# Order of waits, rank products and transposes in the tensor engine's turn_rows step

A Trainium2 kernel in raw Bass, reviewed for correctness before it was run.

## The reference

~~~python
import numpy as np
import jax
import jax.numpy as jnp
def _softmax(x, axis=-1):
    return jax.nn.softmax(x, axis=axis)
def _gelu(x):
    return jax.nn.gelu(x, approximate=True)
def _silu(x):
    return jax.nn.silu(x)
def _sigmoid(x):
    return jax.nn.sigmoid(x)
def _layernorm(x, axis=-1, eps=1e-05):
    m = jnp.mean(x, axis=axis, keepdims=True)
    v = jnp.var(x, axis=axis, keepdims=True)
    return (x - m) / jnp.sqrt(v + eps)
def _scatter_add(tgt, idx, src, axis=0):
    return tgt.at[idx].add(src)
def _segment_sum(src, seg, n):
    return jax.ops.segment_sum(src, seg, n)
kernel_name = 'mk_flamingo_gated_d1_seqx_r8_b4b61e'
def setup_inputs(seed: int=0):
    np.random.seed(seed)
    _w = jnp.asarray
    def _rec_inputs():
        import jax
        import jax.numpy as jnp
        _rk = jax.random.key(seed)
        x = 2.818e-05 + 1 * jax.random.normal(jax.random.fold_in(_rk, 1), (16, 128, 128), jnp.float32)
        _lenS = 128 - jax.random.randint(jax.random.fold_in(_rk, 7), (16,), 0, max(1, 128 // 4) + 1, jnp.int32)
        _lenS2 = 128 - jax.random.randint(jax.random.fold_in(_rk, 8), (16,), 0, max(1, 128 // 4) + 1, jnp.int32)
        _ctx_2048P = jax.random.normal(jax.random.fold_in(_rk, 11), (16, 16, 256), jnp.float32)
        _ctx_2048c = jax.random.dirichlet(jax.random.fold_in(_rk, 511), 0.3 * jnp.ones((16,), jnp.float32), (16, 128))
        _ctx_2048t = jnp.einsum('bsk,bkd->bsd', _ctx_2048c, _ctx_2048P)
        _ctx_2048t = _ctx_2048t * jax.lax.rsqrt(jnp.mean(jnp.square(_ctx_2048t)) + 1e-12) * 0.953939
        ctx_2048 = -0.000125008 + 0.999885 * (_ctx_2048t + 0.3 * jax.random.normal(jax.random.fold_in(_rk, 611), (16, 128, 256), jnp.float32))
        _validS = jnp.arange(128)[None, :] < _lenS[:, None]
        _validS2 = jnp.arange(128)[None, :] < _lenS2[:, None]
        _causal = jnp.tril(jnp.ones((128, 128), dtype=bool))
        mask_BxS2_fk1 = jnp.where(jnp.broadcast_to(_validS2[:, :], (16, 128)), 1.0, 0.0).astype(jnp.float32)
        _g = jax.random.normal(jax.random.fold_in(_rk, 9001), (2, 1), jnp.float32)
        _g = jnp.sign(_g) * jnp.maximum(jnp.abs(_g), 1.0) + (_g == 0) * 1.0
        g_xattn = _g[0]
        g_ffn = _g[1]
        return (x, ctx_2048, mask_BxS2_fk1, g_xattn, g_ffn)
    x, ctx_2048, mask_BxS2_fk1, g_xattn, g_ffn = _rec_inputs()
    def _L0_xattn_setup():
        import jax, jax.numpy as jnp
        import numpy as np
        B, S, T = (32, 64, 64)
        SRC_SIZE, TGT_SIZE, OUT_SIZE, NUM_HEAD = (256, 128, 128, 8)
        HEAD_DIM = OUT_SIZE // NUM_HEAD
        key = jax.random.key(seed)
        ks = jax.random.split(key, 12)
        src = jax.random.normal(ks[0], (B, S, SRC_SIZE), dtype=jnp.float32)
        tgt = jax.random.normal(ks[1], (B, T, TGT_SIZE), dtype=jnp.float32)
        src_mask = (jax.random.uniform(ks[2], (B, S)) > 0.3).astype(jnp.float32)
        src_mask = src_mask.at[:, 0].set(1.0)
        tgt_mask = (jax.random.uniform(ks[3], (B, T)) > 0.3).astype(jnp.float32)
        tgt_mask = tgt_mask.at[:, 0].set(1.0)
        def lin(k, out_f, in_f):
            return jax.random.normal(k, (out_f, in_f), dtype=jnp.float32) / np.sqrt(in_f)
        W_src = lin(ks[4], 2 * OUT_SIZE, SRC_SIZE)
        b_src = jnp.zeros((2 * OUT_SIZE,), jnp.float32)
        W_tgt = lin(ks[5], OUT_SIZE, TGT_SIZE)
        b_tgt = jnp.zeros((OUT_SIZE,), jnp.float32)
        W_out = lin(ks[6], OUT_SIZE, OUT_SIZE + TGT_SIZE)
        b_out = jnp.zeros((OUT_SIZE,), jnp.float32)
        return {'src': src, 'tgt': tgt, 'src_mask': src_mask, 'tgt_mask': tgt_mask, 'W_src': W_src, 'b_src': b_src, 'W_tgt': W_tgt, 'b_tgt': b_tgt, 'W_out': W_out, 'b_out': b_out}
    _L0_xattn_all = _L0_xattn_setup()
    _L0_xattn_in = {k: v for k, v in _L0_xattn_all.items() if k in ('W_src', 'b_src', 'W_tgt', 'b_tgt', 'W_out', 'b_out')}
    del _L0_xattn_all
    def _L0_ffn_setup():
        import jax, jax.numpy as jnp
        import numpy as np
        TOP_K = 2
        ROUTE_SCALE = 1.0
        EPS = 1e-20
        key = jax.random.key(seed)
        ks = jax.random.split(key, 8)
        dim, hid, E, X = (128, 352, 8, 1)
        std = 0.02
        x = jax.random.normal(ks[0], (2, 256, dim), dtype=jnp.float32)
        w1 = jax.random.normal(ks[1], (E, hid, dim), dtype=jnp.float32) * std
        w2 = jax.random.normal(ks[2], (E, dim, hid), dtype=jnp.float32) * std
        w3 = jax.random.normal(ks[3], (E, hid, dim), dtype=jnp.float32) * std
        new_w1 = jax.random.normal(ks[4], (X, hid, dim), dtype=jnp.float32) * std
        new_w2 = jnp.zeros((X, dim, hid), dtype=jnp.float32)
        new_w3 = jax.random.normal(ks[5], (X, hid, dim), dtype=jnp.float32) * std
        gate_weight = jax.random.normal(ks[6], (E, dim), dtype=jnp.float32) * std
        new_gate_weight = jax.random.normal(ks[7], (X, dim), dtype=jnp.float32) * std
        gate_bias = jnp.zeros((X,), dtype=jnp.float32)
        return dict(x=x, w1=w1, w2=w2, w3=w3, new_w1=new_w1, new_w2=new_w2, new_w3=new_w3, gate_weight=gate_weight, new_gate_weight=new_gate_weight, gate_bias=gate_bias)
    _L0_ffn_all = _L0_ffn_setup()
    _L0_ffn_in = {k: v for k, v in _L0_ffn_all.items() if k in ('w1', 'w2', 'w3', 'new_w1', 'new_w2', 'new_w3', 'gate_weight', 'new_gate_weight', 'gate_bias')}
    del _L0_ffn_all
    return {'x': x, 'ctx_2048': ctx_2048, 'mask_BxS2_fk1': mask_BxS2_fk1, 'g_xattn': g_xattn, 'g_ffn': g_ffn, 'L0_xattn_W_src': _L0_xattn_in['W_src'], 'L0_xattn_b_src': _L0_xattn_in['b_src'], 'L0_xattn_W_tgt': _L0_xattn_in['W_tgt'], 'L0_xattn_b_tgt': _L0_xattn_in['b_tgt'], 'L0_xattn_W_out': _L0_xattn_in['W_out'], 'L0_xattn_b_out': _L0_xattn_in['b_out'], 'L0_ffn_w1': _L0_ffn_in['w1'], 'L0_ffn_w2': _L0_ffn_in['w2'], 'L0_ffn_w3': _L0_ffn_in['w3'], 'L0_ffn_new_w1': _L0_ffn_in['new_w1'], 'L0_ffn_new_w2': _L0_ffn_in['new_w2'], 'L0_ffn_new_w3': _L0_ffn_in['new_w3'], 'L0_ffn_gate_weight': _L0_ffn_in['gate_weight'], 'L0_ffn_new_gate_weight': _L0_ffn_in['new_gate_weight'], 'L0_ffn_gate_bias': _L0_ffn_in['gate_bias']}
def reference(x, ctx_2048, mask_BxS2_fk1, g_xattn, g_ffn, L0_xattn_W_src, L0_xattn_b_src, L0_xattn_W_tgt, L0_xattn_b_tgt, L0_xattn_W_out, L0_xattn_b_out, L0_ffn_w1, L0_ffn_w2, L0_ffn_w3, L0_ffn_new_w1, L0_ffn_new_w2, L0_ffn_new_w3, L0_ffn_gate_weight, L0_ffn_new_gate_weight, L0_ffn_gate_bias):
    import jax
    import jax.numpy as jnp
    def _L0_xattn_ref(src, tgt, src_mask, tgt_mask, W_src, b_src, W_tgt, b_tgt, W_out, b_out):
        import jax, jax.numpy as jnp
        import numpy as np
        B, S, T = (32, 64, 64)
        SRC_SIZE, TGT_SIZE, OUT_SIZE, NUM_HEAD = (256, 128, 128, 8)
        HEAD_DIM = OUT_SIZE // NUM_HEAD
        b, s, _ = src.shape
        t = tgt.shape[1]
        src_trans = jnp.einsum('bsf,of->bso', src, W_src) + b_src
        tgt_trans = jnp.einsum('btf,of->bto', tgt, W_tgt) + b_tgt
        src_trans = src_trans * src_mask[:, :, None]
        tgt_trans = tgt_trans * tgt_mask[:, :, None]
        src_key, src_val = jnp.split(src_trans, 2, axis=2)
        k = src_key.reshape(b, s, NUM_HEAD, HEAD_DIM)
        v = src_val.reshape(b, s, NUM_HEAD, HEAD_DIM)
        q = tgt_trans.reshape(b, t, NUM_HEAD, HEAD_DIM)
        scores = jnp.einsum('bthd,bshd->bhts', q, k) / np.sqrt(HEAD_DIM)
        scores = jnp.where(src_mask[:, None, None, :] == 0, -jnp.inf, scores)
        attn = jax.nn.softmax(scores, axis=-1)
        tgt_update = jnp.einsum('bhts,bshd->bthd', attn, v).reshape(b, t, OUT_SIZE)
        cat_tgt = jnp.concatenate([tgt, tgt_update], axis=2)
        return jnp.einsum('btf,of->bto', cat_tgt, W_out) + b_out
    def _L0_ffn_ref(x, w1, w2, w3, new_w1, new_w2, new_w3, gate_weight, new_gate_weight, gate_bias):
        import jax, jax.numpy as jnp
        import numpy as np
        TOP_K = 2
        ROUTE_SCALE = 1.0
        EPS = 1e-20
        bs, slen, dim = x.shape
        x_flat = x.reshape(-1, dim)
        ew1 = jnp.concatenate([w1, new_w1], axis=0)
        ew2 = jnp.concatenate([w2, new_w2], axis=0)
        ew3 = jnp.concatenate([w3, new_w3], axis=0)
        gate = jnp.concatenate([gate_weight, new_gate_weight], axis=0)
        e_orig = w1.shape[0]
        e_tot = gate.shape[0]
        bias = jnp.concatenate([jnp.zeros((e_orig,), x.dtype), gate_bias])
        scores = jax.nn.sigmoid((x_flat @ gate.T + bias).astype(jnp.float32))
        top_scores, selected = jax.lax.top_k(scores, TOP_K)
        top_scores = top_scores / (jnp.sum(top_scores, axis=-1, keepdims=True) + EPS)
        top_scores = top_scores * ROUTE_SCALE
        onehot = jax.nn.one_hot(selected, e_tot, dtype=jnp.float32)
        cw = jnp.einsum('tk,tke->te', top_scores, onehot)
        out = jnp.zeros_like(x_flat)
        for e in range(e_tot):
            h = jax.nn.silu(x_flat @ ew1[e].T) * (x_flat @ ew3[e].T)
            out = out + cw[:, e:e + 1] * (h @ ew2[e].T)
        return out.reshape(bs, slen, dim)
    x = x + jnp.tanh(g_xattn[0]) * _L0_xattn_ref(ctx_2048, _layernorm(x, axis=-1), mask_BxS2_fk1, mask_BxS2_fk1, L0_xattn_W_src, L0_xattn_b_src, L0_xattn_W_tgt, L0_xattn_b_tgt, L0_xattn_W_out, L0_xattn_b_out)
    x = x + jnp.tanh(g_ffn[0]) * _L0_ffn_ref(_layernorm(x, axis=-1), L0_ffn_w1, L0_ffn_w2, L0_ffn_w3, L0_ffn_new_w1, L0_ffn_new_w2, L0_ffn_new_w3, L0_ffn_gate_weight, L0_ffn_new_gate_weight, L0_ffn_gate_bias)
    return x
_drawn_inputs = setup_inputs
def setup_inputs(seed=0):
    import zlib
    import numpy as np
    out = dict(_drawn_inputs(seed))
    spreads = {'L0_xattn_b_src': (0.0, 0.1),
     'L0_xattn_b_tgt': (0.0, 0.8),
     'L0_xattn_b_out': (0.0, 0.1),
     'L0_ffn_new_w2': (0.0, 0.8)}
    factors = {'L0_ffn_w1': 8.0,
     'L0_ffn_w2': 8.0,
     'L0_ffn_w3': 8.0,
     'L0_ffn_new_w1': 5.917,
     'L0_ffn_new_w3': 5.871,
     'L0_ffn_gate_weight': 7.78,
     'L0_ffn_new_gate_weight': 6.76}
    for name, (base, spread) in spreads.items():
        noise = np.random.default_rng([zlib.crc32(name.encode()), seed]).standard_normal(out[name].shape)
        drawn = base * np.exp(spread * noise) if base else spread * noise
        out[name] = jnp.asarray(drawn.astype(out[name].dtype))
    for name, factor in factors.items():
        out[name] = (out[name] * factor).astype(out[name].dtype)
    return out
~~~

## The kernel before

This version passed the check below.

Parts that the change does not touch are left out, as marked.

~~~python
from contextlib import ExitStack
import concourse.bass as bass
from concourse import mybir
ALU = mybir.AluOpType
ACT = mybir.ActivationFunctionType
AX = mybir.AxisListType
F32 = mybir.dt.float32
BF16 = mybir.dt.bfloat16
I32 = mybir.dt.int32
F32R = mybir.dt.float32r
P = 128
NB = 16
D = 128
FC = 2
H, HD = 8, 16
HP = 32
UN = 4
NG = NB // UN
GT = UN * P
NE, HID = 9, 352
CH = [0, 128, 224]
NC = len(CH)
KH_POOL, KH_DVE = 1, 2
HH, RH = H // 2, P // 2
NT = 2 * NB + NE - 1
TR = 8
PARTS = [slice(0, 4), slice(4, 8), slice(8, 12), slice(12, 14), slice(14, 16)]
RW = D + 2
C_ID, C_WEIGHT = D, D + 1
CAP = NB * P + P
EARLY = (TR, TR)
TILES = EARLY + (NT - sum(EARLY),)
PACK, SHIFT = TR // 2, NE
NOWHERE = 1 << 20
SCALE = HD ** -0.5
MASKED = -1.0e30
LN_EPS = 1e-5
TOP_EPS = 1e-20
KNEE = 8.0
FLOOR = -88.72
STRETCH = 1024.0
CONSTS = {"ident": P, "head_rows": HH, "experts": NE, "rows_below": P, "first_rows": NE, "first_ids": 2 * UN, "nowhere": 1}
ROW_CONSTS = {"first_tiles": NE, "experts_upto": NE * NE, "tiles": NT, "digits": NT}
ROUNDER = 1.5 * 2.0 ** 23
NCTX, WARM = 3, 24
def build(nc, x, ctxT, mask, maskT, g2, consts, row_consts, w_srcT, b_src, w_tgtT, b_tgt, w_outT, b_out,
          w13T, w2T, gateT, gate_b, x_rows, y_rows, out):
    with ExitStack() as ctx:
        def sb(name, shape, dt=F32):
            return ctx.enter_context(nc.sbuf_tensor(name, shape, dt))
        def ps(name, shape):
            return ctx.enter_context(nc.psum_tensor(name, shape, F32))
        def sem(name):
            return ctx.enter_context(nc.semaphore(name))
# ... lines 55 to 85 left out
        GZ = UN * NE
# ... lines 87 to 115 left out
        with ExitStack() as projections:
            mask_b, ctx_r, xn1, xn1T, kT = (projections.enter_context(nc.sbuf_tensor(n, shape, F32)) for n, shape in (
# ... lines 118 to 148 left out
        pt_a, pt_b, pt_copied, pv, o_copied = sem("pt_a"), sem("pt_b"), sem("pt_copied"), sem("pv"), sem("o_copied")
        o_turned, rdened, normed, ul_turned, ul_copied = (sem(n) for n in ("o_turned", "rdened", "normed", "ul_turned", "ul_copied"))
        o_mm, x2_done, eps_added, var2, rstd2, ln2 = (sem(n) for n in (
            "o_mm", "x2_done", "eps_added", "var2", "rstd2", "ln2"))
        lg_mm, lg_kept, lg_ready, sig_exp, route_chain = (sem(n) for n in (
            "lg_mm", "lg_kept", "lg_ready", "sig_exp", "route_chain"))
# ... lines 155 to 164 left out
        def routed(k, r, at):
            group, rest = divmod(k - at, UN)
            return group if r == at % UN and 0 <= group < NG else None
        def on(k, lag):
            return 0 <= k - lag < NB
        def after(b, n):
# ... lines 171 to 180 left out
        def has(k, lag):
            return not isinstance(k, int) or 0 <= k - lag < NT
        @block.sync
        def _(sp):
# ... lines 185 to 250 left out
        def _(act):
# ... lines 252 to 305 left out
            def step(k, r, i):
                if on(k, 1):
                    b, q = k - 1, (r - 1) % 2
                    if after(b, 2):
# ... lines 310 to 313 left out
                    nc.scalar.copy(probsT[:, q, UN:H, :], pt_ps[:, 1, :, :]).then_inc(pt_copied, 1)
                if on(k, 2) or on(k, 3):
                    turned_back(k)
                if on(k, 0):
                    exps(k, r, 0)
                if on(k, 1):
                    b = k - 1
                    act.wait_ge(pv, b + 1)
                    if after(b, 2):
                        act.wait_ge(o_turned, b - 1)
                    nc.scalar.copy(oT[:, (r - 1) % 2, :, :], ps_a[:, 0:2 * P].rearrange("p (a t) -> p a t", a=2)).then_inc(o_copied, 1)
                if on(k, 0):
                    exps(k, r, 1)
                if k < 2:
                    high(7 + k)
                if routed(k, r, 6) is not None:
                    sigmoid_exps(routed(k, r, 6))
            def sigmoid_exps(g):
# ... lines 332 to 335 left out
            def turned_back(k):
                act.wait_ge(ul_turned, k - 1)
                if k >= 4:
                    act.wait_ge(o_mm, min(k - 3, NB))
                low, high = 0 if on(k, 2) else 1, 2 if on(k, 3) else 1
                nc.scalar.copy(ulT[:, k % 2, low:high, :], ps_b[:, low * P:high * P].rearrange("p (a t) -> p a t", a=high - low)).then_inc(ul_copied, 1)
            turns(step)
            nc.scalar.preload_act_table(ACT.Silu)
            def tile(k, r, i):
                if has(k, 0):
                    act.wait_ge(x_turned, k + 1)
                    if not isinstance(k, int) or k >= 2:
                        act.wait_ge(h3_mm, k - 1)
                    nc.scalar.copy(xg_high[:, r % 2, :], bank[6][:, 0:P]).then_inc(x_high, 1)
                if has(k, 1):
                    t, q = k - 1, (r - 1) % 2
                    act.wait_ge(h1_mm, t + 1)
                    if not isinstance(t, int) or t >= 2:
                        act.wait_ge(hid_done, t - 1)
                    nc.scalar.activation(gated[:, q, :], bank[q][:, 0:HID], ACT.Silu).then_inc(silu_done, 1)
                if has(k, 3):
                    t, place = k - 3, (r - 3) % TR
                    turn = i if r >= 3 else i - 1
                    act.wait_ge(y_mm, t + 1)
                    if not isinstance(k, int) or t >= TR:
                        act.wait_ge(st_y[place], turn * 16)
                    nc.scalar.activation(yt[:, place, :], bank[5][:, 0:D], ACT.Copy, scale=xg[:, place, C_WEIGHT:C_WEIGHT + 1]).then_inc(y_done, 1)
                if has(k, 2):
                    t, q = k - 2, r % 2
                    act.wait_ge(hid_turned, t + 1)
                    if not isinstance(t, int) or t >= 2:
                        act.wait_ge(y_mm, t - 1)
                    nc.scalar.copy(hidT[:, q, :, :], bank[4][:, 0:NC * P].rearrange("p (c t) -> p c t", c=NC)).then_inc(hid_copied, 1)
# ... lines 369 to 378 left out
        def _(pool):
# ... lines 380 to 412 left out
            def step(k, r, i):
                if on(k, 0):
                    if after(k, UN):
                        pool.wait_ge(pv, k - UN + 1)
                    nc.gpsimd.tensor_tensor(v_cur[:, r, :, 0:HD + 1], vals[:, k, :, :], factors[:, k:k + 1, :].to_broadcast([P, H, HD + 1]), ALU.mult).then_inc(v_set, 1)
                if on(k, 3):
                    rstd2_of(k - 3)
                for p in range(UN):
                    if routed(k, r, 2 * UN + 1 + min(p, 2)) is not None:
                        scatter(routed(k, r, 2 * UN + 1 + min(p, 2)), p)
                if on(k, 3):
                    keep(k - 3)
            def keep(b):
                par, place = b // UN % 2, b % UN
                pool.wait_ge(ln2, b + 1)
                nc.gpsimd.tensor_copy(stage[:, par, 1, place, 0:D], stage[:, par, 0, place, 0:D]).then_inc(kept, 1)
            def rstd2_of(b):
# ... lines 430 to 470 left out
        def _(dve):
# ... lines 472 to 541 left out
            LINKS = {"clamp": 1, "keys": 4, "choose": 3, "weigh": 4, "place": 2}
# ... lines 543 to 608 left out
            def unturn(b, q):
# ... lines 610 to 615 left out
                nc.vector.tensor_tensor(upd[:, q, :].rearrange("p (h d) -> p h d", h=H), turned[:, :, 0:HD],
                                        rden[:, q, :].unsqueeze(2).to_broadcast([P, H, HD]), ALU.mult).then_inc(normed, 1)
            def norm2(b):
                q, par, place = b % 2, b // UN % 2, b % UN
# ... lines 620 to 622 left out
                nc.vector.scalar_tensor_tensor(stage[:, par, 0, place, 0:D], xs[:, b, :], mv2[:, q, 0:1], rs2[:, q:q + 1].to_broadcast([P, D]),
                                               ALU.subtract, ALU.mult).then_inc(ln2, 1)
            def logits_of(g):
                dve.wait_ge(lg_mm, g * UN + UN)
# ... lines 627 to 632 left out
            def second(b):
# ... lines 634 to 636 left out
                dve.wait_ge(o_mm, b + 1)
                nc.vector.tensor_tensor(xs[:, b, :], ps_b[:, 2 * P:3 * P], xs[:, b, :], ALU.add).then_inc(x2_done, 1)
                dve.wait_ge(x2_done, b * 2 + 1)
                nc.vector.bn_stats(st2[:, q, :], xs[:, b, :]).then_inc(x2_done, 1)
                dve.wait_ge(x2_done, b * 2 + 2)
                if b >= 2:
                    dve.wait_ge(ln2, b - 1)
                nc.vector.bn_aggr(mv2[:, q, :], st2[:, q, :]).then_inc(var2, 1)
            def step(k, r, i):
                if on(k, 0):
                    maxima(k, r, 0)
                if on(k, 2):
                    unturn(k - 2, r % 2)
                if on(k, 3):
                    norm2(k - 3)
                if on(k, 0):
                    maxima(k, r, 1)
                if 2 + k < NE:
                    low(2 + k)
                if routed(k, r, UN + 3) is not None:
                    make_keys(routed(k, r, UN + 3))
                if routed(k, r, 2 * UN) is not None:
                    weigh(routed(k, r, 2 * UN))
                if k == 3 * UN + 1:
                    table_counts(0)
                if k == 3 * UN + 2:
                    table_rows(0)
                if on(k, 2):
                    dve.wait_ge(o_mm, k - 1)
                    if routed(k, r, UN + 2) is not None:
                        logits_of(routed(k, r, UN + 2))
                    if routed(k, r, 2 * UN) is not None:
                        keep_ranks(routed(k, r, 2 * UN))
                    second(k - 2)
                if routed(k, r, UN + 3) is not None:
                    choose(routed(k, r, UN + 3))
                if routed(k, r, 2 * UN) is not None:
                    place_rows(routed(k, r, 2 * UN))
                    label_rows(routed(k, r, 2 * UN))
                if routed(k, r, UN + 2) is not None:
                    clamp(routed(k, r, UN + 2))
            table_links = [0]
# ... lines 679 to 687 left out
                    dve.wait_ge(ld_row, 16)
                spare = (P - 1) / 2 if n == len(EARLY) else -(P - 1) / 2
                rows = placed[0:1, (n + 1) % 2, UN, :]
                table_link(nc.vector.tensor_scalar(in_tiles[:], rows, spare, 1.0 / P, ALU.add, ALU.mult))
                table_link(nc.vector.scalar_tensor_tensor(tile_count[:], in_tiles[:], ROUNDER, part["first_tiles"][0:1], ALU.add, ALU.subtract))
                table_link(nc.vector.tensor_tensor(tiles_of[:], tile_count[:], used[:, 0:NE], ALU.subtract))
                table_link(nc.vector.tensor_tensor(upto[:], part["experts_upto"][0:1].rearrange("p (e f) -> p e f", e=NE),
                                                   tiles_of[:].unsqueeze(1).to_broadcast([1, NE, NE]), ALU.mult))
                table_link(nc.vector.tensor_reduce(end[:], upto[:], AX.X, ALU.add))
                nc.vector.scalar_tensor_tensor(jump[:], used[:, 1:NE + 1], float(CAP // P), tile_count[:], ALU.add, ALU.subtract)
                table_link(nc.vector.tensor_tensor(passed[:, first], part["tiles"][0:1, first].unsqueeze(2).to_broadcast(by_expert),
                                                   end[:].unsqueeze(1).to_broadcast(by_expert), ALU.is_ge))
            def table_rows(n):
                tiles, first, by_expert = table_span(n)
                at = sum(TILES[:n])
                packs = slice(at // PACK, (at + tiles) // PACK)
                table_link(nc.vector.tensor_tensor(jumped[:, first], passed[:, first], jump[:].unsqueeze(1).to_broadcast(by_expert), ALU.mult))
                nc.vector.tensor_reduce(expert_f[:, first], passed[:, first], AX.X, ALU.add)
                table_link(nc.vector.tensor_reduce(row_f[:, first], jumped[:, first], AX.X, ALU.add))
                nc.vector.scalar_tensor_tensor(digits[:, first], expert_f[:, first], NE - 1.0, part["digits"][0:1, first], ALU.min, ALU.mult)
                table_link(nc.vector.scalar_tensor_tensor(row_f[:, first], row_f[:, first], used[:, 0:1], part["tiles"][0:1, first], ALU.add, ALU.add))
                nc.vector.tensor_scalar(row_of[:, at:at + tiles], row_f[:, first], float(NE * CAP // P), float(P), ALU.min, ALU.mult).then_inc(rows_known, 1)
                table_link(nc.vector.tensor_reduce(packed_f[:, packs], digits[:, first].rearrange("p (n d) -> p n d", d=PACK), AX.X, ALU.add))
                nc.vector.tensor_copy(experts_packed[:, packs], packed_f[:, packs]).then_inc(table_set, 1)
            def table_used(n):
                tiles, first, by_expert = table_span(n)
                table_link(nc.vector.tensor_scalar(reach[:, 1:NE + 1], end[:], float(tiles), None, ALU.min))
                if n:
                    table_link(nc.vector.tensor_tensor(step_of[:], reach[:, 1:NE + 1], reach[:, 0:NE], ALU.subtract))
                    table_link(nc.vector.tensor_tensor(used[:, 0:NE], used[:, 0:NE], step_of[:], ALU.add))
                else:
                    table_link(nc.vector.tensor_tensor(used[:, 0:NE], reach[:, 1:NE + 1], reach[:, 0:NE], ALU.subtract))
            turns(step)
            unturn(NB - 1, 1)
            def tile(k, r, i):
                if has(k, 0):
                    dve.wait_ge(x_high, k + 1)
                    if not isinstance(k, int) or k >= 2:
                        dve.wait_ge(h3_mm, k - 1)
                    nc.vector.tensor_tensor(xg_low[:, r % 2, :], bank[6][:, 0:P], xg_high[:, r % 2, :].bitcast(F32), ALU.subtract).then_inc(x_low, 1)
                if has(k, 1):
                    t, q = k - 1, (r - 1) % 2
                    dve.wait_ge(silu_done, t + 1)
                    dve.wait_ge(h3_mm, t + 1)
                    if not isinstance(t, int) or t >= 2:
                        dve.wait_ge(hid_turned, t - 1)
                    nc.vector.tensor_tensor(hid[:, q, :], gated[:, q, :], bank[2 + q][:, 0:HID], ALU.mult).then_inc(hid_done, 1)
                if has(k, 3):
                    t, place = k - 3, (r - 3) % TR
                    turn = i if r >= 3 else i - 1
                    dve.wait_ge(ld_tile[place], turn * 16 + 16)
                    if not isinstance(k, int) or t >= TR:
                        dve.wait_ge(st_y[place], turn * 16)
                    nc.vector.tensor_copy(ids_in[:, place:place + 1], xg[:, place, C_ID:C_ID + 1]).then_inc(ids_cast, 1)
            def between(k):
                if k == 0:
                    norm2(NB - 2)
                    table_used(0)
                if k == 1:
                    second(NB - 1)
                if k == 2:
                    norm2(NB - 1)
                    table_counts(1)
                    logits_of(NG - 1)
                    clamp(NG - 1)
                if k == 3:
                    table_rows(1)
                if k == 4:
                    make_keys(NG - 1)
                if k == 5:
                    choose(NG - 1)
                if k == 6:
                    weigh(NG - 1)
                    keep_ranks(NG - 1)
                    place_rows(NG - 1)
                    label_rows(NG - 1)
                if k == 7:
                    table_used(1)
                    table_counts(2)
                if k == 8:
                    table_rows(2)
            tile_turns(dve, tile, between)
            for g, here in enumerate(PARTS):
                dve.wait_ge(ld_y[g], 16)
                for c in range(2):
                    nc.vector.tensor_tensor(xs[:, here, :], xs[:, here, :], ys[:, here, c, :], ALU.add).then_inc(y_added, 1)
                    dve.wait_ge(y_added, 2 * g + c + 1)
        @block.tensor
        def _(pe):
            pe.wait_ge(ones_set, 1)
            for n in range(WARM):
                nc.tensor.matmul(bank[5], ones[:], ones[:].unsqueeze(1).to_broadcast([P, UN, P]), start=True, stop=True)
            pe.wait_ge(ld_src, 16)
            for j in range(NG):
                r, here = j % 2, j % NCTX
                pe.wait_ge(ld_ctx[j], 16)
                pe.wait_ge(v_done, j + 1)
                for b in range(UN):
                    for f in range(FC):
                        last = nc.tensor.matmul(bank[0][:, b * P:(b + 1) * P], ctx_r[:, here, f, b * P:(b + 1) * P], w_src[:, f, D:2 * D],
                                                start=(f == 0), stop=(f == FC - 1))
                last.then_inc(v_mm, 1)
                if j == 0:
                    pe.wait_ge(ld_first, 2 * 16)
                pe.wait_ge(ln1, j + 1)
                pe.wait_ge(xn1_copied, j + 1)
                for b in range(UN):
                    last = nc.tensor.transpose(ps_a[:, b * P:(b + 1) * P], xn1[:, r, b, :], ident)
                last.then_inc(xn1_turned, 1)
                pe.wait_ge(k_done, j + 1)
                for f in range(FC):
                    last = nc.tensor.matmul(bank[1], w_src[:, f, 0:D], ctx_r[:, here, f, :], start=(f == 0), stop=(f == FC - 1))
                last.then_inc(k_mm, 1)
                pe.wait_ge(xn1_copied, j + 2)
                pe.wait_ge(q_done, j + 1)
                nc.tensor.matmul(bank[2], w_tgt[:], xn1T[:, r, :], start=True, stop=True).then_inc(q_mm, 1)
                pe.wait_ge(scaled_w, 1)
                pe.wait_ge(r_done, j + 1)
                for b in range(UN):
                    last = nc.tensor.matmul(bank[3][:, b * P:(b + 1) * P], xn1T[:, r, b * P:(b + 1) * P], w_outg[:, 0, :], start=True, stop=True)
                last.then_inc(r_mm, 1)
            def score_products(k, r, pair, half):
                rows, heads = slice(half * RH, (half + 1) * RH), slice(2 * pair, 2 * pair + 2)
                nc.tensor.matmul(score_ps[:, r % 2, half * HH + 2 * pair:half * HH + 2 * pair + 2, :], qT[rows, k * P:(k + 1) * P],
                                 kheads[rows, heads, k * P:(k + 1) * P], start=(pair == 0), stop=False, tile_position=(half * RH, 0),
                                 skip_group_check=True)
            def score_bias(k, r, half):
                rows = slice(half * RH, (half + 1) * RH)
                nc.tensor.matmul(score_ps[:, r % 2, half * HH:(half + 1) * HH, :], share[rows, :],
                                 bias_b[rows, k * P:(k + 1) * P].unsqueeze(1).to_broadcast([RH, HH, P]),
                                 start=False, stop=True, tile_position=(half * RH, 0), skip_group_check=True).then_inc(scores, 1)
            def step(k, r, i):
                if k == 0:
                    pe.wait_ge(q_done, NG + 1)
                if k == 1:
                    pe.wait_ge(r_done, NG + 1)
                if isinstance(k, int) and k == UN:
                    pe.wait_ge(kh_pool, NG + 2)
                    pe.wait_ge(kh_dve, NG)
                    pe.wait_ge(kh_act, NG + 2)
                    pe.wait_ge(bias_set, 1 + NG)
                if on(k, 0):
                    if after(k, 2):
                        pe.wait_ge(prob, 2 * k - 2)
                    for pair in range(2):
                        for half in range(2):
                            score_products(k, r, pair, half)
                    for half in range(2):
                        score_bias(k, r, half)
                if on(k, 2):
                    turn_out(k - 2)
                if on(k, 1):
                    b, q = k - 1, (r - 1) % 2
                    for half, done in enumerate((pt_a, pt_b)):
                        pe.wait_ge(prob, 2 * b + half + 1)
                        if after(b, 1):
                            pe.wait_ge(pt_copied, b * 2 - 1 + half)
                        for h in range(UN):
                            last = nc.tensor.transpose(pt_ps[:, half, h, :], probs[:, q, half * UN + h, :], ident)
                        last.then_inc(done, 1)
                if on(k, 2) or on(k, 3):
                    turn_rows(k)
                if on(k, 1):
                    b, q, place = k - 1, (r - 1) % 2, (r - 1) % UN
                    pe.wait_ge(v_set, b + 1)
                    if after(b, 1):
                        pe.wait_ge(o_copied, b)
                    for h in range(H):
                        pe.wait_ge(pt_copied, b * 2 + 1 + h // UN) if h % UN == 0 else None
                        row = HP * (h % UN)
                        last = nc.tensor.matmul(ps_a[row:row + HP, (h // UN) * P:(h // UN + 1) * P], v_cur[:, place, h, :], probsT[:, q, h, :],
                                                start=True, stop=True, tile_position=(0, row))
                    last.then_inc(pv, 1)
                if on(k, 2) or on(k, 3):
                    gate_and_out(k)
            def rank(g):
                pe.wait_ge(chosen, g + 1)
                sel, at = both[:].rearrange("p b e -> p (b e)"), 3 * P + GZ
                nc.tensor.matmul(ps_b[:, at:at + GZ], rows_below[:], sel, start=True, stop=False, skip_group_check=True)
                for n in range(1, UN):
                    nc.tensor.matmul(ps_b[:, at + n * NE:at + GZ], ones[:], sel[:, 0:(UN - n) * NE], start=False, stop=(n == UN - 1), skip_group_check=True)
                for b in range(UN):
                    last = nc.tensor.matmul(ps_b[:, at + GZ:at + GZ + NE], ones[:], both[:, b, :], start=(b == 0), stop=(b == UN - 1), skip_group_check=True)
                last.then_inc(ranked, 1)
            def keep_busy(free_bank, times):
                for n in range(times):
                    nc.tensor.matmul(bank[free_bank], ones[:], ones[:].unsqueeze(1).to_broadcast([P, UN, P]), start=True, stop=True)
            def turn_out(b):
                if b == NB - 2:
                    keep_busy(2 * (b % 2), 3)
                pe.wait_ge(o_copied, b + 1)
                if b >= 1:
                    pe.wait_ge(x2_done, (b - 1) * 2 + 1)
                for a in range(2):
                    last = nc.tensor.transpose(ps_b[:, a * P:(a + 1) * P], oT[:, b % 2, a, :], ident)
                last.then_inc(o_turned, 1)
            def turn_rows(k):
                if on(k, 2):
                    if k >= 3 * UN and k % UN == 0:
                        keep_busy(2 * ((k - 1) % 2), 8 if k < NB else 5)
                    pe.wait_ge(normed, k - 1)
                    if routed(k, k % UN, 2 * UN) is not None:
                        rank(routed(k, k % UN, 2 * UN))
                    last = nc.tensor.transpose(ps_b[:, 0:P], upd[:, k % 2, :], ident)
                if on(k, 3):
                    b = k - 3
                    pe.wait_ge(ln2, b + 1)
                    if not on(k, 2):
                        pe.wait_ge(x2_done, NB * 2 - 1)
                    last = nc.tensor.transpose(ps_b[:, P:2 * P], stage[:, b // UN % 2, 0, b % UN, 0:D], ident)
                last.then_inc(ul_turned, 1)
            def gate_and_out(k):
                pe.wait_ge(ul_copied, k - 1)
                if on(k, 3):
                    at = 3 * P + (k - 3) % UN * NE
                    nc.tensor.matmul(ps_b[:, at:at + NE], ulT[:, k % 2, 1, :], gate_w[:], start=True, stop=True).then_inc(lg_mm, 1)
                if on(k, 2):
                    nc.tensor.matmul(ps_b[:, 2 * P:3 * P], ulT[:, k % 2, 0, :], w_outg[:, 1, :], start=True, stop=True).then_inc(o_mm, 1)
            pe.wait_ge(v_done, NG + 1)
            pe.wait_ge(k_done, NG + 1)
            pe.wait_ge(kh_pool, 2 + 2)
            pe.wait_ge(kh_dve, 2)
            pe.wait_ge(kh_act, 2 + 2)
            pe.wait_ge(bias_set, 1 + 2)
            pe.wait_ge(ld_gate, 2 * 16)
            turns(step)
            turn_out(NB - 1)
            pe.wait_ge(table_set, 1)
            pe.wait_ge(w_low, NE)
            pe.wait_ge(ld_w2, 16)
            early, late, unpacked = pe.alloc_register("early"), pe.alloc_register("late"), {}
            def unpack_next(i, n):
                pe.reg_load(late if n % 2 else early, experts_packed[0:1, bass.ds(i * 2 + n, 1)])
            def expert(at):
                if at not in unpacked:
                    pack = pe.snap(early if 0 <= at < PACK else late, min_val=0, max_val=SHIFT ** PACK - 1)
                    unpacked[at] = pe.snap(pack // SHIFT ** (at % PACK) % SHIFT)
                return unpacked[at]
            def hidden(dst, q, e, a):
                def of(w):
                    return w[:, bass.ds(e, 1), a, :].rearrange("p o h -> p (o h)")
                nc.tensor.matmul(dst[:, 0:HID], xg_low[:, q, :], of(w13_high), start=True, stop=False)
                nc.tensor.matmul(dst[:, 0:HID], xg_high[:, q, :], of(w13_low), start=False, stop=False)
                return nc.tensor.matmul(dst[:, 0:HID], xg_high[:, q, :], of(w13_high), start=False, stop=True)
            unpack_next(0, 0)
            def tile(k, r, i):
                if r == 0:
                    unpacked.clear()
                if has(k, 0):
                    if r % PACK == PACK - 1:
                        if isinstance(k, int) and r == TR - 1:
                            pe.wait_ge(table_set, i + 2)
                        unpack_next(i, r // PACK + 1)
                    pe.wait_ge(ld_tile[r], i * 16 + 16)
                    if not isinstance(k, int) or k >= 1:
                        pe.wait_ge(x_low, k)
                    nc.tensor.transpose(bank[6][:, 0:P], xg[:, r, 0:D], ident).then_inc(x_turned, 1)
                if has(k, 1):
                    t, q = k - 1, (r - 1) % 2
                    e = expert(r - 1)
                    pe.wait_ge(x_low, t + 1)
                    if not isinstance(t, int) or t >= 2:
                        pe.wait_ge(hid_done, t - 1)
                    hidden(bank[q], q, e, 0).then_inc(h1_mm, 1)
                    hidden(bank[2 + q], q, e, 1).then_inc(h3_mm, 1)
                if has(k, 3):
                    t3, q3 = k - 3, (r - 3) % 2
                    e3 = expert(r - 3)
                    pe.wait_ge(hid_copied, t3 + 1)
                    if not isinstance(t3, int) or t3 >= 1:
                        pe.wait_ge(y_done, t3)
                    for c in range(NC):
                        last = nc.tensor.matmul(bank[5][:, 0:D], hidT[:, q3, c, :], w2[:, bass.ds(e3, 1), c, :].rearrange("p o d -> p (o d)"),
                                                start=(c == 0), stop=(c == NC - 1))
                    last.then_inc(y_mm, 1)
                if has(k, 2):
                    t2, q2 = k - 2, r % 2
                    pe.wait_ge(hid_done, t2 + 1)
                    if not isinstance(t2, int) or t2 >= 1:
                        pe.wait_ge(hid_copied, t2)
                    for c, c0 in enumerate(CH):
                        last = nc.tensor.transpose(bank[4][:, c * P:(c + 1) * P], hid[:, q2, c0:c0 + P], ident)
                    last.then_inc(hid_turned, 1)
            def between(k):
                if k == 0:
                    keep_busy(0, 2)
                    turn_rows(NB + 1)
                if k == 1:
                    gate_and_out(NB + 1)
                if k == 2:
                    keep_busy(0, 4)
                    turn_rows(NB + 2)
                    gate_and_out(NB + 2)
                if k == 4:
                    keep_busy(0, 4)
                if k == 6:
                    rank(NG - 1)
            tile_turns(pe, tile, between)
def kernel(x, ctx_2048, mask_BxS2_fk1, g_xattn, g_ffn, L0_xattn_W_src, L0_xattn_b_src, L0_xattn_W_tgt, L0_xattn_b_tgt,
           L0_xattn_W_out, L0_xattn_b_out, L0_ffn_w1, L0_ffn_w2, L0_ffn_w3, L0_ffn_new_w1, L0_ffn_new_w2, L0_ffn_new_w3,
           L0_ffn_gate_weight, L0_ffn_new_gate_weight, L0_ffn_gate_bias):
    import numpy as np
    import concourse.bacc as bacc
    from concourse.bass_utils import run_bass_kernel_spmd
    def split(a):
        return a.reshape(-1, P, a.shape[1]).transpose(1, 0, 2)
    ew1 = np.concatenate([L0_ffn_w1, L0_ffn_new_w1], axis=0)
    ew2 = np.concatenate([L0_ffn_w2, L0_ffn_new_w2], axis=0)
    ew3 = np.concatenate([L0_ffn_w3, L0_ffn_new_w3], axis=0)
    w2_rows = np.zeros((NE, NC * P, D), np.float32)
    w2_rows[:, :2 * P] = ew2.transpose(0, 2, 1)[:, :2 * P]
    w2_rows[:, NC * P + 2 * P - HID:] = ew2.transpose(0, 2, 1)[:, 2 * P:]
    parts = {
        "ident": np.eye(P),
        "head_rows": (np.arange(P)[:, None] // HD % HH == np.arange(HH)) * SCALE,
        "experts": np.arange(NE),
        "first_tiles": ROUNDER + np.arange(NE) * (CAP // P),
        "experts_upto": (np.arange(NE)[None, :] <= np.arange(NE)[:, None]).reshape(-1),
        "tiles": np.arange(NT),
        "first_rows": np.arange(NE) * CAP,
        "first_ids": (np.arange(UN) * 2 + np.arange(2)[:, None]).reshape(1, -1) + np.arange(P)[:, None] * 2 * NB,
        "nowhere": NOWHERE + np.arange(P)[:, None],
        "digits": np.tile(float(SHIFT) ** np.arange(PACK), NT // PACK),
        "rows_below": np.arange(P)[:, None] < np.arange(P)[None, :],
    }
    consts = np.concatenate([np.broadcast_to(parts[n], (P, w)) for n, w in CONSTS.items()], axis=1).astype(np.float32)
    row_consts = np.concatenate([parts[n] for n in ROW_CONSTS]).astype(np.float32).reshape(1, -1)
    arrays = {
        "x": x,
        "ctxT": split(np.asarray(ctx_2048).reshape(NB * P, FC * P).T),
        "mask": np.asarray(mask_BxS2_fk1).reshape(-1),
        "maskT": np.asarray(mask_BxS2_fk1).T,
        "g2": np.concatenate([g_xattn, g_ffn]),
        "consts": consts,
        "row_consts": row_consts,
        "w_srcT": split(np.asarray(L0_xattn_W_src).T),
        "b_src": L0_xattn_b_src,
        "w_tgtT": np.asarray(L0_xattn_W_tgt).T,
        "b_tgt": L0_xattn_b_tgt,
        "w_outT": split(np.asarray(L0_xattn_W_out).T),
        "b_out": L0_xattn_b_out,
        "w13T": np.stack([ew1.transpose(0, 2, 1), ew3.transpose(0, 2, 1)], axis=2),
        "w2T": w2_rows.reshape(NE, NC, P, D).transpose(0, 2, 1, 3),
        "gateT": np.concatenate([L0_ffn_gate_weight, L0_ffn_new_gate_weight], axis=0).T,
        "gate_b": np.concatenate([np.zeros(NE - 1, np.float32), L0_ffn_gate_bias]),
    }
    arrays = {"in_" + k: np.ascontiguousarray(v) for k, v in arrays.items()}
    nc = bacc.Bacc("TRN2", target_bir_lowering=False, num_devices=1)
    args = [nc.dram_tensor(k, v.shape, mybir.dt.from_np(v.dtype), kind="ExternalInput").ap() for k, v in arrays.items()]
    out = nc.dram_tensor("out_0", (NB, P, D), F32, kind="ExternalOutput").ap()
    x_rows = nc.dram_tensor("x_rows", (NE * CAP + P, RW), F32).ap()
    y_rows = nc.dram_tensor("y_rows", (2 * NB * P, D), F32).ap()
    build(nc, *args, x_rows, y_rows, out)
    r = run_bass_kernel_spmd(nc, [arrays], core_ids=[0])
    return r.results[0]["out_0"]
~~~

## The change

The tensor queue should not sit idle waiting for the normalised attention update when it has independent work. The rank products for a finished group need only `chosen`, so they are issued ahead of the wait on `normed`. The waits for both row transposes (`normed`, `ln2` and, in the last trip, `x2_done`) are gathered in front, so the two transposes into `ps_b` run back to back under one `ul_turned` increment.

~~~diff
--- before.py
+++ after.py
@@ -884,17 +884,19 @@
             def turn_rows(k):
                 if on(k, 2):
                     if k >= 3 * UN and k % UN == 0:
                         keep_busy(2 * ((k - 1) % 2), 8 if k < NB else 5)
-                    pe.wait_ge(normed, k - 1)
                     if routed(k, k % UN, 2 * UN) is not None:
                         rank(routed(k, k % UN, 2 * UN))
+                    pe.wait_ge(normed, k - 1)
+                if on(k, 3):
+                    pe.wait_ge(ln2, k - 2)
+                    if not on(k, 2):
+                        pe.wait_ge(x2_done, NB * 2 - 1)
+                if on(k, 2):
                     last = nc.tensor.transpose(ps_b[:, 0:P], upd[:, k % 2, :], ident)
                 if on(k, 3):
                     b = k - 3
-                    pe.wait_ge(ln2, b + 1)
-                    if not on(k, 2):
-                        pe.wait_ge(x2_done, NB * 2 - 1)
                     last = nc.tensor.transpose(ps_b[:, P:2 * P], stage[:, b // UN % 2, 0, b % UN, 0:D], ident)
                 last.then_inc(ul_turned, 1)
             def gate_and_out(k):
                 pe.wait_ge(ul_copied, k - 1)
~~~

## The check

The check is the build for the chip, then a run in the instruction-level simulator with its race detector on. The run must end, and the outputs must be finite and agree with the reference within bounds. The ways it can end:

A. it passes
B. a data race: two accesses to the same memory (SBUF, PSUM or DRAM) that nothing orders, a PSUM bank conflict among them
C. a semaphore race: a wait that different increments can meet, or an increment or clear that is not ordered with a wait and can change what the wait sees
D. deadlock or hang: instructions wait on each other for ever, whether the build finds the cycle, the simulator stops, or the run times out
E. NaN or inf turns up in an output or on the way
F. wrong values: finite, but they differ from the reference by more than the check allows
G. a read of memory that was never written or still holds another tile's data, or an access out of bounds
H. the build refuses the kernel: no space, an operand or instruction that the hardware rules do not allow, or a check of the builder such as low-precision accumulation
I. the chip stops the program with an error

## The review, before the run

**Layout of `ps_b`.** It holds the turned output and later the update and row transposes in columns 0:256, the output product in 256:384, logits in 384:420 (`GZ` = 36), and rank results in 420:465. That is at most 512 fp32 columns, so all of it is one 2 KiB bank. The Trainium skill's PSUM page says accesses by two engines to one bank and quadrant collide even at disjoint columns, so order is needed per bank.

**Least trusted: `rank(g)` against `unturn(k - 2)`.** `rank` runs for `routed(k, k % UN, 2 * UN)`, which gives k = 8, 12, 16 and g = 0, 1, 2. Its writes to `ps_b[:, 420:465]` cover all 128 partitions.

- At k = 8 the PE runs `turn_out(6)`, which transposes into `ps_b[:, 0:256]` and increments `o_turned`.
- The vector engine's `unturn(6)` then reads `turned[:, :, 0:HD]` and increments `normed`. The definition of `turned` is not shown, but `turn_out` puts the data in `ps_b`.
- Before the change, `pe.wait_ge(normed, k - 1)` (normed ≥ 7, so `unturn(6)` is done) stood ahead of `rank(0)`.
- Now `rank(0)` is held only by `pe.wait_ge(chosen, g + 1)`, that is chosen ≥ 1.
- `choose(0)` is issued when `routed(k, r, UN + 3)` holds, at k = 7, near the end of that vector step. `unturn(6)` comes in vector step 8, after `maxima(8, r, 0)`. So `chosen` says nothing about `unturn(6)`.

The other PE waits before `rank` do not cover it. `o_copied` and `pt_copied` come from the scalar engine. `x2_done` ≥ 11 covers `second(5)`, which is in vector step 7. The `prob` waits concern the `exps` of blocks 6 and 7. Nothing orders the rank writes against the vector reads of the same bank.

Timing also makes overlap likely at k = 8. There is no `keep_busy` there (`k >= 3 * UN`), so `rank` can start as soon as `chosen` arrives, while the vector engine does one maximum and then reads `ps_b`. The same missing edge exists at k = 12 and 16.

**The rest of the kernel orders this bank as a whole.** `dve.wait_ge(o_mm, k - 1)` stands before `logits_of` and `keep_ranks`, although the `o_mm` columns are disjoint from theirs. `pe.wait_ge(x2_done, NB * 2 - 1)` protects a transpose into 128:256 from a read of 256:384. The old `normed` wait did the same for `rank`.

**Other users of the bank at `rank`: safe.** The scalar copy of trip k-1 is closed by `ul_copied` in `gate_and_out(k - 1)`. `second(k - 3)` is closed by `x2_done` in `turn_out(k - 2)`. Older logits and rank reads precede that in vector order.

**Moved transposes: safe.** `upd` is still read after normed ≥ k-1. `stage` is still read after ln2 ≥ k-2, the same value as b+1. At k = 18 only the second transpose runs, after ln2 ≥ 16 and x2_done ≥ 31. At k = 2 only the first runs.

**Counts and deadlock: safe.** `ul_turned` still rises once per trip, on the last transpose. Delaying the first transpose until `ln2` holds back no signal, since its own completion was never published alone. `norm2(k - 3)` needs `second(k - 3)` from the previous vector step and the Pool result, not this trip's `ul_turned`. `choose` does not depend on this trip's PE work after `rank`.

**Semaphores: safe.** No increment moved to another semaphore, and no clear was added.

**Numerics: safe by data flow.** `rank`'s `start=True` clears only written-bits. The transposes it might affect are already complete, and later groups start their own. Columns do not overlap, so a plain byte comparison would find no clash and values would come out right; the fault is bank order.

**Shapes and build: safe.** Operands are unchanged, and `last` is defined on every path.

Chances: A 0.11, B 0.83, C 0.01, D 0.02, E 0.00, F 0.01, G 0.01, H 0.01, I 0.00.

Forecast: B.

## The result

The version failed with a data race.

~~~text
PsumBankConflict: PSUM bank conflict (core 0): PE WRITE(ps_b) and the earlier DVE READ(ps_b) both use PSUM bank 7, partitions 0-31, and nothing orders them: the earlier instruction is DVE instruction #148 and engine PE is only synchronized with DVE instructions through #146. Two engines may not access one 2048-byte PSUM bank within the same 32-partition quadrant at the same time, reads included and whether or not their bytes overlap (here partitions 0-127 on DVE and 0-127 on PE): the bank is one single-ported RAM per partition and the hardware does not arbitrate. On trn2 the NEFF runs to completion and NRT reports TRAINIUM_NC_ERROR_TYPE_PSUM_COLLISION (NRT_EXEC_COMPLETED_WITH_ERR, code 1004), a colliding read can return corrupted data and a colliding Activation or DVE write is mostly dropped; measured for every pairing of a PE write, an Activation read or write and a DVE read or write in one block, clean across quadrants and across banks. Order the two with a semaphore wait, or put them on different banks. (neuron-cc's scheduler fences such pairs, in a pass concourse does not run; Tile serializes the accesses to each PSUM bank.)
Prior Instruction I-2058 : DVE Reciprocal wait:S[o_turned]>=7 out=[dt.float32@rden_set:[[16, 128], [1, 8]]] in=[dt.float32@ps_b_set+16:[[512, 128], [32, 8]]]  update:S[rdened]++1
Current Instruction I-3254 :  PE Matmult wait:S[chosen]>=1 out=[dt.float32@ps_b_set+420:[[512, 128], [1, 36]]] in=[dt.bfloat16@both_set:[[36, 128], [1, 36]], dt.bfloat16@rows_below_set:[[128, 128], [1, 128]]] start_tensor_calc=True stop_tensor_calc=False tile_size=(128, 128) tile_position=(0, 0) 
~~~

## The repair

A later version passed the same check. Against the failing version:

~~~diff
--- before.py
+++ after.py
@@ -879,21 +879,21 @@
                 if b >= 1:
                     pe.wait_ge(x2_done, (b - 1) * 2 + 1)
                 for a in range(2):
                     last = nc.tensor.transpose(ps_b[:, a * P:(a + 1) * P], oT[:, b % 2, a, :], ident)
                 last.then_inc(o_turned, 1)
             def turn_rows(k):
                 if on(k, 2):
                     if k >= 3 * UN and k % UN == 0:
                         keep_busy(2 * ((k - 1) % 2), 8 if k < NB else 5)
+                    pe.wait_ge(normed, k - 1)
                     if routed(k, k % UN, 2 * UN) is not None:
                         rank(routed(k, k % UN, 2 * UN))
-                    pe.wait_ge(normed, k - 1)
                 if on(k, 3):
                     pe.wait_ge(ln2, k - 2)
                     if not on(k, 2):
                         pe.wait_ge(x2_done, NB * 2 - 1)
                 if on(k, 2):
                     last = nc.tensor.transpose(ps_b[:, 0:P], upd[:, k % 2, :], ident)
                 if on(k, 3):
                     b = k - 3
                     last = nc.tensor.transpose(ps_b[:, P:2 * P], stage[:, b // UN % 2, 0, b % UN, 0:D], ident)
~~~

## Why

**The lines.** The failing version put these lines in front of the wait on `normed`:

`if routed(k, k % UN, 2 * UN) is not None:`
`rank(routed(k, k % UN, 2 * UN))`

After that, `rank` was held back on the vector side only by `pe.wait_ge(chosen, g + 1)` and by whatever earlier waits the PE had passed.

**Which trip.** `routed` with `at = 8` first gives a group at k = 8, which is g = 0, so the wait is chosen ≥ 1. The message shows `wait:S[chosen]>=1` on the matmul, with its output at `ps_b_set+420` and 36 columns wide. That is `3 * P + GZ` = 384 + 36, and `start_tensor_calc=True` makes it the first product in `rank(0)`.

The other party waits on `S[o_turned]>=7`. `turn_out` increments `o_turned` once per block, so the seventh increment is `turn_out(6)`, issued at k = 8. The reader is therefore the reciprocal belonging to `unturn(6)`. It reads from column 16 in steps of 32 over 8 heads, which are columns 16 to 240.

**Why nothing orders them.** On the vector engine, `choose(0)` is issued in step 7, because `routed(k, r, UN + 3)` first holds there. In step 8 the engine runs `maxima(k, r, 0)` and then `unturn(k - 2, r % 2)`. So `chosen` can reach 1 before the reciprocal has run.

On the PE, `turn_out(6)` comes earlier in the same trip and releases the reciprocal. The PE then goes on through the probability transposes to `turn_rows(8)`. `keep_busy` is not called there, since k < `3 * UN`, and in any case it would be a delay and not an order.

The checker found the PE synchronised with the vector engine through #146, while the reciprocal is #148. The columns 16 to 240 and 420 to 455 do not overlap. The conflict is over bank 7 itself, which one engine may read while the other writes in the same quadrants.

**The repair.** `pe.wait_ge(normed, k - 1)` is back in front of `rank`. At k = 8 it asks for normed ≥ 7. `normed` is incremented by the multiply that ends `unturn`, which uses `turned` and `rden` and follows the reciprocal. Once it has arrived, the reads of the bank by `unturn(6)` are over.

This is a real edge between reader and writer, so it cures the fault and does not merely silence the check. The price is that `rank` no longer overlaps the normalisation.

**Lines with no part in it.** The repaired version keeps `pe.wait_ge(ln2, k - 2)` and the `x2_done` wait hoisted ahead of both transposes, keeps the transposes back to back, and passes. Those moves were harmless.

**Not settled.** The run stopped at the first conflict. The same code order exists at k = 12 (g = 1) and k = 16 (g = 2), and whether those trips would have been reported too is not run. Which semaphore carried the PE to #146 is not shown, because the bodies of `maxima` and `choose` and the start of `unturn` are left out.

## On a chip

Yes, it can do harm: the Trainium skill's page on PSUM reports that a TensorE write and a VectorE read overlapping on one bank and quadrant raise `PSUM_COLLISION` even at disjoint columns, and that colliding reads mostly get wrong data, a smaller share of it for smaller footprints. The reported read takes 8 values per partition, by the name `rden` the softmax denominators. Whether the two accesses really overlap in time in this kernel was not run on a chip.

## The review in hindsight

The review was right, and the deciding step was comparing the two vector-side places: "`choose(0)` is issued when `routed(k, r, UN + 3)` holds, at k = 7", against "`unturn(6)` comes in vector step 8". From that it followed that `chosen` could not cover the read. It also worked out that `ps_b` fits one bank and judged the order by bank rather than by columns, which is what the message objects to.

Two small points could not be settled from the lines shown. It named the reader as the access to `turned[:, :, 0:HD]`, which does read the bank, while the first reported reader is the reciprocal on the columns at offset 16 of each head, in the same `unturn`; that instruction's line is left out above. It also said that "the vector engine does one maximum" before the read, which the lines shown do not establish, since the body of `maxima` is left out; the message's #146 and #148 leave one vector instruction between them, which agrees with it.

## What to carry to other kernels

When a wait is moved later past other instructions, list everything the wait was ordering, not only the operand it seems to be named for. Here a wait that looked like a data wait for one transpose was also the only edge keeping the rank writes behind the vector engine's `unturn` reads of the same bank. In PSUM, check each pair of engines by bank and 32-partition quadrant, since disjoint columns do not make unordered accesses safe. A semaphore from an earlier point in the other engine's queue says nothing about what that engine does afterwards.
